# Routing-rank matmuls rebuilt on prefix sums, attention biases split into three bf16 rows, and the second normalisation's vector instruction

A Trainium2 kernel in raw Bass, reviewed for correctness before it was run.

## The reference

~~~python
import numpy as np
import jax
import jax.numpy as jnp
def _softmax(x, axis=-1):
    return jax.nn.softmax(x, axis=axis)
def _gelu(x):
    return jax.nn.gelu(x, approximate=True)
def _silu(x):
    return jax.nn.silu(x)
def _sigmoid(x):
    return jax.nn.sigmoid(x)
def _layernorm(x, axis=-1, eps=1e-05):
    m = jnp.mean(x, axis=axis, keepdims=True)
    v = jnp.var(x, axis=axis, keepdims=True)
    return (x - m) / jnp.sqrt(v + eps)
def _scatter_add(tgt, idx, src, axis=0):
    return tgt.at[idx].add(src)
def _segment_sum(src, seg, n):
    return jax.ops.segment_sum(src, seg, n)
kernel_name = 'mk_macaron_d1_jaxref_r8_d97eaf'
def setup_inputs(seed: int=0):
    np.random.seed(seed)
    _w = jnp.asarray
    def _L0_attn_setup():
        import jax, jax.numpy as jnp
        import numpy as np
        HIDDEN = 128
        TILE = 128
        key = jax.random.key(seed)
        ks = jax.random.split(key, 9)
        B, S, D = (2, 512, HIDDEN)
        s = 1.0 / np.sqrt(D)
        return {'batch': jax.random.normal(ks[0], (B, S, D), jnp.float32), 'Wq': jax.random.normal(ks[1], (D, D), jnp.float32) * s, 'bq': jax.random.normal(ks[2], (D,), jnp.float32) * 0.01, 'Wk': jax.random.normal(ks[3], (D, D), jnp.float32) * s, 'bk': jax.random.normal(ks[4], (D,), jnp.float32) * 0.01, 'Wv': jax.random.normal(ks[5], (D, D), jnp.float32) * s, 'bv': jax.random.normal(ks[6], (D,), jnp.float32) * 0.01, 'Wo': jax.random.normal(ks[7], (D, D), jnp.float32) * s, 'bo': jax.random.normal(ks[8], (D,), jnp.float32) * 0.01}
    _L0_attn_in = _L0_attn_setup()
    def _L0_ffn_setup():
        import jax, jax.numpy as jnp
        import numpy as np
        TOP_K = 2
        E = 8
        D = 128
        F = 256
        B, S = (2, 128)
        key = jax.random.key(seed)
        ks = jax.random.split(key, 8)
        sc = 0.02
        return {'x_bsD': jax.random.normal(ks[0], (B, S, D), dtype=jnp.float32), 'router_DE': jax.random.normal(ks[1], (D, E), dtype=jnp.float32) * sc, 'w_in_shared_FD': jax.random.normal(ks[2], (F, D), dtype=jnp.float32) * sc, 'w_out_shared_DF': jax.random.normal(ks[3], (D, F), dtype=jnp.float32) * sc, 'w_swiglu_FD': jax.random.normal(ks[4], (F, D), dtype=jnp.float32) * sc, 'w_in_eDF': jax.random.normal(ks[5], (E, D, F), dtype=jnp.float32) * sc, 'w_swiglu_eDF': jax.random.normal(ks[6], (E, D, F), dtype=jnp.float32) * sc, 'w_out_eFD': jax.random.normal(ks[7], (E, F, D), dtype=jnp.float32) * sc}
    _L0_ffn_in = _L0_ffn_setup()
    _d = {'L0_attn_batch': _L0_attn_in['batch'], 'L0_attn_Wq': _L0_attn_in['Wq'], 'L0_attn_bq': _L0_attn_in['bq'], 'L0_attn_Wk': _L0_attn_in['Wk'], 'L0_attn_bk': _L0_attn_in['bk'], 'L0_attn_Wv': _L0_attn_in['Wv'], 'L0_attn_bv': _L0_attn_in['bv'], 'L0_attn_Wo': _L0_attn_in['Wo'], 'L0_attn_bo': _L0_attn_in['bo'], 'L0_ffn_router_DE': _L0_ffn_in['router_DE'], 'L0_ffn_w_in_shared_FD': _L0_ffn_in['w_in_shared_FD'], 'L0_ffn_w_out_shared_DF': _L0_ffn_in['w_out_shared_DF'], 'L0_ffn_w_swiglu_FD': _L0_ffn_in['w_swiglu_FD'], 'L0_ffn_w_in_eDF': _L0_ffn_in['w_in_eDF'], 'L0_ffn_w_swiglu_eDF': _L0_ffn_in['w_swiglu_eDF'], 'L0_ffn_w_out_eFD': _L0_ffn_in['w_out_eFD']}
    _x0 = _d['L0_attn_batch']
    _d['L0_attn_batch'] = jax.random.normal(jax.random.fold_in(jax.random.key(seed), 1), (16, 512, 128), dtype=_x0.dtype)
    del _x0
    return _d
def reference(L0_attn_batch, L0_attn_Wq, L0_attn_bq, L0_attn_Wk, L0_attn_bk, L0_attn_Wv, L0_attn_bv, L0_attn_Wo, L0_attn_bo, L0_ffn_router_DE, L0_ffn_w_in_shared_FD, L0_ffn_w_out_shared_DF, L0_ffn_w_swiglu_FD, L0_ffn_w_in_eDF, L0_ffn_w_swiglu_eDF, L0_ffn_w_out_eFD):
    def _L0_attn_ref(batch, Wq, bq, Wk, bk, Wv, bv, Wo, bo):
        import jax, jax.numpy as jnp
        import numpy as np
        HIDDEN = 128
        TILE = 128
        B, S, D = batch.shape
        scale = 1.0 / np.sqrt(D)
        T = S // TILE
        q = batch @ Wq.T + bq
        k = batch @ Wk.T + bk
        v = batch @ Wv.T + bv
        k_t = k.reshape(B, T, TILE, D)
        v_t = v.reshape(B, T, TILE, D)
        scores = jnp.einsum('bqd,btkd->btqk', q, k_t) * scale
        w = jax.nn.softmax(scores, axis=-1)
        out = jnp.einsum('btqk,btkd->bqd', w, v_t)
        norm = w.sum(axis=-1).sum(axis=1)[..., None]
        out = out / (norm + 1e-06)
        return out @ Wo.T + bo
    def _L0_ffn_ref(x_bsD, router_DE, w_in_shared_FD, w_out_shared_DF, w_swiglu_FD, w_in_eDF, w_swiglu_eDF, w_out_eFD):
        import jax, jax.numpy as jnp
        import numpy as np
        TOP_K = 2
        E = 8
        D = 128
        F = 256
        B, S = (2, 128)
        b, s, d = x_bsD.shape
        x_aD = x_bsD.reshape(-1, d)
        a = x_aD.shape[0]
        scores_aE = x_aD @ router_DE
        topv_aK, topi_aK = jax.lax.top_k(scores_aE, TOP_K)
        masked_aE = jnp.full_like(scores_aE, -jnp.inf)
        masked_aE = masked_aE.at[jnp.arange(a)[:, None], topi_aK].set(topv_aK)
        gates_Ea = jax.nn.sigmoid(masked_aE.astype(jnp.float32)).astype(x_aD.dtype).T
        routed_in_EaD = x_aD[None, :, :] * gates_Ea[:, :, None]
        routed_in_EaD = jax.lax.stop_gradient(routed_in_EaD)
        mid_EaF = jnp.einsum('ead,edf->eaf', routed_in_EaD, w_in_eDF)
        sw_EaF = jnp.einsum('ead,edf->eaf', routed_in_EaD, w_swiglu_eDF)
        h_EaF = jax.nn.silu(mid_EaF) * sw_EaF
        out_EaD = jnp.einsum('eaf,efd->ead', h_EaF, w_out_eFD)
        shared_aF = jax.nn.silu(x_aD @ w_in_shared_FD.T) * (x_aD @ w_swiglu_FD.T)
        shared_out_aD = jax.lax.stop_gradient(shared_aF @ w_out_shared_DF.T)
        out_aD = shared_out_aD + jnp.sum(out_EaD, axis=0)
        return out_aD.reshape(b, s, d)
    x = L0_attn_batch
    x = x + 0.5 * _L0_ffn_ref(_layernorm(x, axis=-1), L0_ffn_router_DE, L0_ffn_w_in_shared_FD, L0_ffn_w_out_shared_DF, L0_ffn_w_swiglu_FD, L0_ffn_w_in_eDF, L0_ffn_w_swiglu_eDF, L0_ffn_w_out_eFD)
    x = x + _L0_attn_ref(_layernorm(x, axis=-1), L0_attn_Wq, L0_attn_bq, L0_attn_Wk, L0_attn_bk, L0_attn_Wv, L0_attn_bv, L0_attn_Wo, L0_attn_bo)
    x = x + 0.5 * _L0_ffn_ref(_layernorm(x, axis=-1), L0_ffn_router_DE, L0_ffn_w_in_shared_FD, L0_ffn_w_out_shared_DF, L0_ffn_w_swiglu_FD, L0_ffn_w_in_eDF, L0_ffn_w_swiglu_eDF, L0_ffn_w_out_eFD)
    return x
_drawn_inputs = setup_inputs
def setup_inputs(seed=0):
    import zlib
    import numpy as np
    out = dict(_drawn_inputs(seed))
    spreads = {}
    factors = {'L0_attn_bq': 8.0,
     'L0_attn_bk': 8.0,
     'L0_attn_bv': 5.242,
     'L0_attn_bo': 5.433,
     'L0_ffn_router_DE': 8.0,
     'L0_ffn_w_in_shared_FD': 6.836,
     'L0_ffn_w_out_shared_DF': 6.76,
     'L0_ffn_w_swiglu_FD': 6.826,
     'L0_ffn_w_in_eDF': 8.0,
     'L0_ffn_w_swiglu_eDF': 8.0,
     'L0_ffn_w_out_eFD': 8.0}
    for name, (base, spread) in spreads.items():
        noise = np.random.default_rng([zlib.crc32(name.encode()), seed]).standard_normal(out[name].shape)
        drawn = base * np.exp(spread * noise) if base else spread * noise
        out[name] = jnp.asarray(drawn.astype(out[name].dtype))
    for name, factor in factors.items():
        out[name] = (out[name] * factor).astype(out[name].dtype)
    return out
~~~

## The kernel before

This version passed the check below.

Parts that the change does not touch are left out, as marked.

~~~python
from contextlib import ExitStack
import concourse.bass as bass
from concourse import mybir
F32 = mybir.dt.float32
F32R = mybir.dt.float32r
BF16 = mybir.dt.bfloat16
I32 = mybir.dt.int32
U32 = mybir.dt.uint32
ACT = mybir.ActivationFunctionType
ALU = mybir.AluOpType
AXX = mybir.AxisListType.X
P = 128
BT = 4
TOPK = 2
EPS = 1e-5
ds = bass.ds
class Steps:
    def __init__(self, eng, sem, n=0):
        self.eng, self.sem, self.n = eng, sem, n
    def did(self, ins):
        ins.then_inc(self.sem, 1)
        self.n += 1
# ... lines 23 to 27 left out
def macaron(nc, batch, wq, bq, wk, bk, wv, bv, wo, bo, router, w_in_sh, w_out_sh, w_sw_sh,
            w_in_e, w_sw_e, w_out_e, out):
    B, S, D = batch.shape
    E, _, F = w_in_e.shape
    N = B * S
    T = N // P
    NB = T // BT
    W = BT * P
    G = S // P
    FC = F // P
    assert D == P and S == W and FC == 2 and E == 8
    CAP = N + 2 * P
    SLOTS = 8
    XB = 10
    NT = TOPK * T // 2 + E - 1
    NW = -(-NT // SLOTS)
    NTAB = NW * SLOTS
    DUMMY = 8
    assert NTAB - TOPK * T // 2 <= DUMMY
    AT_DEST, AT_GATE = D, D + 1
    ROW = D + 2
    PADS = TOPK * N
    SCALE = float(D) ** -0.5
    SENT = BT * TOPK * 16
    RB = 4
    AB = 3
    YBUFS = 4
    EARLY = 3
    WOVEN = 6
    LATE = EARLY + WOVEN
    GROUPS = [(0, 1), (1, 4), (4, 8), (8, 12), (12, 16)]
    LAST_OF = {hi - 1: g for g, (lo, hi) in enumerate(GROUPS)}
    FIRST_OF = {lo: g for g, (lo, hi) in enumerate(GROUPS)}
    x_t = batch.rearrange("b (j p) d -> p (b j) d", p=P)
    out_t = out.rearrange("b (j p) d -> p (b j) d", p=P)
    pairs = nc.dram_tensor("pairs", [E * CAP + DUMMY * 2 * P, ROW], F32).ap()
    results = nc.dram_tensor("results", [PADS + (E + DUMMY) * 2 * P, D], F32).ap()
    results_t = results[0:PADS, :].rearrange("(k t p) d -> p k t d", k=TOPK, p=P)
    with ExitStack() as ctx:
        def sb(name, shape, dt=F32, mem=ctx):
            return mem.enter_context(nc.sbuf_tensor(name, shape, dt))
        def sem(name):
            return ctx.enter_context(nc.semaphore(name))
        def sems(name, n):
            return [sem(f"{name}{i}") for i in range(n)]
        bank = [ctx.enter_context(nc.psum_tensor(f"bank{i}", [P, 512], F32)) for i in range(8)]
        X = sb("X", [P, T, D])
        XTR = sb("XTR", [P, N])
        WE = sb("WE", [P, E * 4 * F], F32R)
        WOE = sb("WOE", [P, E * FC * D])
        SHH = sb("SHH", [P, 2 * F], F32R)
        SHL = sb("SHL", [P, 2 * F], F32R)
        WOS = sb("WOS", [P, FC, D])
        WT = sb("WT", [P, 3, D])
        RT = sb("RT", [P, E])
        bq_s = sb("bq_s", [P, 1])
        bk_s = sb("bk_s", [P, 1])
        bias2 = sb("bias2", [2, 2, D], F32R)
        one2 = sb("one2", [2, P], F32R)
        ident = sb("ident", [P, P])
        before = sb("before", [P, P], BF16)
        ones = sb("ones", [P, P], BF16)
        expert_no = sb("expert_no", [P, E])
        region = sb("region", [P, E])
        next_row = sb("next_row", [P, E])
        dest = sb("dest", [P, TOPK, T], I32)
        pad_rows = sb("pad_rows", [P, 2 * E, ROW])
        pad_at = sb("pad_at", [1, E], I32)
        eps_c = sb("eps_c", [P, 1])
        ints = sb("ints", [P, E * 2], I32)
        tile_no = sb("tile_no", [1, NTAB])
# ... lines 99 to 109 left out
        tbl_s = sb("tbl", [1, NTAB, E])
        SC = sb("SC", [P, BT, E])
        TOP = sb("TOP", [P, 2, BT, 8])
        TOPI = sb("TOPI", [P, BT, 8], U32)
        TNH = sb("TNH", [P, 2, BT, TOPK])
        HOT = sb("HOT", [P, BT, TOPK, E])
        HOTB = sb("HOTB", [P, BT, E], BF16)
        RANK = sb("RANK", [P, BT, E])
        PICK = sb("PICK", [P, BT, TOPK, E])
        POS = sb("POS", [P, RB, BT, TOPK], U32)
        vec = sem("vector_steps")
        act_s = sem("scalar_steps")
        pool_s = sem("pool_steps")
        k = dict((n, sem(n)) for n in (
            "router_loaded weights_loaded small_loaded bias_loaded prep_turned prep_split prep_folded prep_done consts "
            "table_done pads_known pads_written padded "
            "std1 stats1 normed xt_turned xt_copied xt_split scored topped gate_raw gated picked ranked "
            "rank_taken pay1 pay2 placed up0 up1 silu0 silu1 hid0 hid1 down shared_added xt_high weights_high "
            "half_added xs_scaled xs_turned xs_high xs_low e_weights e_up0 e_up1 e_silu e_hid e_down e_out "
# ... lines 129 to 145 left out
        def x_block(b):
            return X[:, BT * b:BT * b + BT, :]
        def x_tile(b, j):
            return X[:, BT * b + j:BT * b + j + 1, :]
        def chunk(ap, j):
            return ap[:, j * P:(j + 1) * P]
        block = ctx.enter_context(nc.Block())
        vec_at = [0]
        def pe_rank(pe, n, to):
            pe.wait_ge(k["picked"], n + 1)
            if n:
                pe.wait_ge(k["rank_taken"], n)
            rk = to[:, 64:64 + BT * E]
            hot = HOTB[:, :, :].rearrange("p j e -> p (j e)")
            pe.matmul(rk, before[:, :], hot, start=True, stop=False)
            for s in range(1, BT):
                pe.matmul(rk[:, s * E:], ones[:, :], hot[:, 0:(BT - s) * E], start=False, stop=(s == BT - 1))
            tot = to[:, 64 + BT * E:64 + (BT + 1) * E]
            for j in range(BT):
                mm = pe.matmul(tot, ones[:, :], hot[:, j * E:(j + 1) * E], start=(j == 0), stop=(j == BT - 1))
            mm.then_inc(k["ranked"], 1)
        def pe_turn(pe, n, pay, to):
            pe.wait_ge(k["normed"], n + 1)
            for j in range(BT):
                mm = pe.transpose(chunk(to, j), pay[:, 0, j, 0:D], ident[:, :])
            mm.then_inc(k["xt_turned"], 1)
        def pe_score(pe, n, xt):
# ... lines 173 to 178 left out
        def dve_top(dve, st, n):
# ... lines 180 to 182 left out
            for j in range(BT):
                ins = dve.max(TOP[:, n % 2, j, :], SC[:, j, :])
            ins.then_inc(k["topped"], 1)
        def dve_pick(dve, st, n):
            dve.wait_ge(k["topped"], n + 1)
            for j in range(BT):
                ins = dve.max_index(TOPI[:, j, :], TOP[:, n % 2, j, :], SC[:, j, :])
            st.did(ins)
            st.settle()
            st.did(dve.tensor_tensor(HOT[:, :, :, :],
                                     TOPI[:, :, 0:TOPK].unsqueeze(3).to_broadcast([P, BT, TOPK, E]),
                                     expert_no[:, :].unsqueeze(1).unsqueeze(1).to_broadcast([P, BT, TOPK, E]),
                                     ALU.is_equal))
            st.settle()
            dve.tensor_tensor(HOTB[:, :, :], HOT[:, :, 0, :], HOT[:, :, 1, :], ALU.add).then_inc(k["picked"], 1)
        def dve_place(dve, st, n, buf, ranks):
            dve.wait_ge(k["ranked"], n + 1)
            st.did(dve.tensor_tensor(RANK[:, :, :], ranks[:, 64:64 + BT * E].rearrange("p (j e) -> p j e", e=E),
                                     next_row[:, :].unsqueeze(1).to_broadcast([P, BT, E]), ALU.add))
            st.settle()
            dve.tensor_tensor(next_row[:, :], ranks[:, 64 + BT * E:64 + (BT + 1) * E], next_row[:, :], ALU.add)\
                .then_inc(k["rank_taken"], 1)
            st.did(dve.tensor_tensor(PICK[:, :, :, :], HOT[:, :, :, :],
                                     RANK[:, :, :].unsqueeze(2).to_broadcast([P, BT, TOPK, E]), ALU.mult))
            st.settle()
            with nc.allow_low_precision(reason="row numbers: whole, below 2^24"):
                dve.tensor_reduce(POS[:, buf, :, :], PICK[:, :, :, :], AXX, ALU.add).then_inc(k["placed"], 1)
        def pool_scatter(pool, n, buf, pay, sent):
            pool.wait_ge(k["pay1"], n + 1)
            pool.wait_ge(k["gated"], n + 1)
            pool.wait_ge(k["placed"], n + 1)
            for j in range(BT):
                for c in range(TOPK):
                    pool.indirect_dma_start(pairs, bass.IndirectOffsetOnAxis(ap=POS[:, buf, j, c:c + 1], axis=0),
                                            pay[:, c, j, :], None).then_inc(sent, 16)
        def dve_table_ends(dve, st, ffn):
            dve.wait_ge(k["rank_taken"], NB * (ffn + 1))
# ... lines 220 to 273 left out
        with ExitStack() as mem:
            PAY = sb("PAY1", [P, RB, TOPK, BT, ROW], mem=mem)
            XT1 = XTR[:, 0:RB * W].rearrange("p (r w) -> p r w", r=RB)
            XTH = sb("XTH1", [P, RB, W], F32R, mem=mem)
            XTL = sb("XTL1", [P, RB, W], F32R, mem=mem)
            SSG = sb("SSG1", [P, FC, W], mem=mem)
            HID = sb("HID1", [P, 3, FC * W], mem=mem)
            stage = sb("stage", [P, E * 2 * F], mem=mem)
            wst = sb("wst", [P, 6, D], mem=mem)
            wqo = sb("wqo", [P, 4, D], mem=mem)
            SHT = sb("SHT", [P, 2 * F], mem=mem)
            bv2 = sb("bv2", [P, 2], mem=mem)
            bias_in = sb("bias_in", [2, 2, D], mem=mem)
            bias_hi = sb("bias_hi", [2, 2, D], F32R, mem=mem)
            bias_lo = sb("bias_lo", [2, 2, D], mem=mem)
            spare_a = sb("spare_a", [P, len(GROUPS)], mem=mem)
            ST = sb("ST1", [P, T, 6], mem=mem)
            MV = sb("MV1", [P, T, 2], mem=mem)
            SD = sb("SD1", [P, T], mem=mem)
            RST = sb("RST1", [P, T], mem=mem)
            @block.sync
# ... lines 295 to 314 left out
                             w_out_e.rearrange("e (c p) d -> p e c d", p=P)).then_inc(k["weights_loaded"], 16)
                sp.wait_ge(k["weights_loaded"], 48)
                sp_pad(sp, 0)
            @block.gpsimd
            def _(pool):
                st = Steps(pool, pool_s)
                for m, v in ((ident, 0.0), (before, 1.0), (ones, 1.0), (eps_c, EPS)):
                    ins = pool.memset(m[tuple(slice(None) for _ in m.shape)], v)
                    if m is not eps_c:
                        st.did(ins)
                ins.then_inc(k["prep_done"], 1)
                st.settle()
                st.did(pool.affine_select(out=ident[:, :], in_=ident[:, :], compare_op=ALU.not_equal, fill=1.0,
                                          base=0, pattern=[[-1, P]], channel_multiplier=1))
                st.did(pool.affine_select(out=before[:, :], in_=before[:, :], compare_op=ALU.is_gt, fill=0.0,
                                          base=0, pattern=[[1, P]], channel_multiplier=-1))
                st.did(pool.iota(ints[:, E:2 * E], pattern=[[1, E]], base=0, channel_multiplier=0))
# ... lines 332 to 337 left out
                st.settle()
                pool.memset(pad_rows[:, :, :], 0.0).then_inc(k["prep_done"], 1)
                pool.wait_ge(k["prep_done"], 2)
                st.did(pool.iota(ints[:, :], pattern=[[P, 2 * E]], base=PADS + 2 * E * P, channel_multiplier=1))
                st.settle()
                pool.tensor_copy(pad_rows[:, :, D:D + 1].bitcast(I32), ints[:, :].unsqueeze(2)).then_inc(k["consts"], 1)
                st.did(pool.memset(upto[:, :, :], 1.0))
                st.did(pool.iota(tile_i[:, :], pattern=[[1, NTAB]], base=0, channel_multiplier=0))
# ... lines 346 to 351 left out
                def second(n):
                    b, j = n // BT, n % BT
                    if j == 0:
                        pool.wait_ge(k["normed"], b + 1)
                    pool.tensor_copy(PAY[:, b % RB, 1, j, 0:D], PAY[:, b % RB, 0, j, 0:D]).then_inc(k["pay1"], 1)
                def scatter(n, c):
                    b, j = n // BT, n % BT
# ... lines 359 to 363 left out
                    pool.indirect_dma_start(
                        pairs, bass.IndirectOffsetOnAxis(ap=POS[:, b % RB, j, c:c + 1], axis=0),
                        PAY[:, b % RB, c, j, :], None).then_inc(scattered1[b % RB], 16)
                second(0)
                for n in range(NB * BT):
# ... lines 369 to 372 left out
                    if n == 2 * BT - 1:
                        pool.wait_ge(k["pads_written"], 16)
                        st.did(pool.iota(ints[:, :], pattern=[[P, 2 * E]], base=PADS, channel_multiplier=1))
                        st.settle()
                        pool.tensor_copy(pad_rows[:, :, D:D + 1].bitcast(I32), ints[:, :].unsqueeze(2))\
                            .then_inc(k["consts"], 1)
            @block.scalar
            def _(act):
                act.dma_start(RT[:, :], router).then_inc(k["router_loaded"], 16)
                for n in range(2):
                    act.dma_start(bv2[:, n:n + 1], bv.rearrange("(d a) -> d a", a=1)).then_inc(k["bias_loaded"], 16)
                    act.dma_start(bias_in[n:n + 1, 1, :], bo.rearrange("(a d) -> a d", a=1)).then_inc(k["bias_loaded"], 16)
                act.dma_start(bq_s[:, :], bq.rearrange("(d a) -> d a", a=1)).then_inc(k["bias_loaded"], 16)
                act.dma_start(bk_s[:, :], bk.rearrange("(d a) -> d a", a=1)).then_inc(k["bias_loaded"], 16)
                def deviation(g):
                    lo, hi = BT * GROUPS[g][0], BT * GROUPS[g][1]
                    act.wait_ge(k["stats1"], GROUPS[g][1])
                    act.activation(SD[:, lo:hi], MV[:, lo:hi, 1], ACT.Sqrt, bias=eps_c[:, :]).then_inc(k["std1"], 1)
                    act.activation(spare_a[:, g:g + 1], eps_c[:, :], ACT.Silu)
                def copy(b):
                    act.wait_ge(k["xt_turned"], b + 1)
# ... lines 394 to 403 left out
                       .then_inc(k["gate_raw"], 1)
                def silu(b, c):
                    act.wait_ge(k[f"up{c}"], b + 1)
                    act.activation(SSG[:, c, :], bank[2 + 2 * c][:, :], ACT.Silu).then_inc(k[f"silu{c}"], 1)
                act.wait_ge(k["prep_done"], 2)
                deviation(0)
                act.wait_ge(k["bias_loaded"], 6 * 16)
                act.activation(bq_s[:, :], bq_s[:, :], ACT.Copy, scale=SCALE).then_inc(act_s, 1)
                for i in range(-2, NB):
                    if 0 <= i + 1 < NB:
                        high(i + 1)
                    if i + 5 >= GROUPS[1][1] and i + 5 in LAST_OF:
                        deviation(LAST_OF[i + 5])
# ... lines 417 to 431 left out
            def _(dve):
                st = Steps(dve, vec)
                def moments(b):
# ... lines 435 to 440 left out
                    for j in range(BT):
                        ins = dve.bn_aggr(MV[:, BT * b + j, :], ST[:, BT * b + j, :])
                    ins.then_inc(k["stats1"], 1)
                def inverse(g):
                    lo, hi = BT * GROUPS[g][0], BT * GROUPS[g][1]
# ... lines 446 to 448 left out
                def norm(b):
# ... lines 450 to 453 left out
                    for j in range(BT):
                        t = BT * b + j
                        ins = dve.tensor_scalar(PAY[:, b % RB, 0, j:j + 1, 0:D], x_tile(b, j), MV[:, t, 0:1],
                                                RST[:, t:t + 1], ALU.subtract, ALU.mult)
                    ins.then_inc(k["normed"], 1)
                def gate(b):
                    dve.wait_ge(k["gate_raw"], b + 1)
                    dve.tensor_copy(PAY[:, b % RB, :, :, AT_DEST:AT_DEST + 1].bitcast(I32),
                                    dest[:, :, BT * b:BT * b + BT].unsqueeze(3))
                    dve.tensor_scalar(PAY[:, b % RB, :, :, AT_GATE:AT_GATE + 1],
                                      TNH[:, b % 2, :, :].rearrange("p j c -> p c j").unsqueeze(3),
                                      0.5, 0.5, ALU.mult, ALU.add).then_inc(k["gated"], 1)
                def low(b):
                    dve.wait_ge(k["xt_high"], b + 1)
                    if b >= RB:
                        dve.wait_ge(k["up1"], b - RB + 1)
                    dve.tensor_tensor(XTL[:, b % RB, :], XT1[:, b % RB, :], XTH[:, b % RB, :].bitcast(F32),
                                      ALU.subtract).then_inc(k["xt_split"], 1)
                def product(b, c):
                    dve.wait_ge(k[f"silu{c}"], b + 1)
                    dve.tensor_tensor(HID[:, b % 3, c * W:(c + 1) * W], bank[3 + 2 * c][:, :], SSG[:, c, :], ALU.mult)\
                       .then_inc(k[f"hid{c}"], 1)
                def add(b):
                    dve.wait_ge(k["down"], b + 1)
                    dve.scalar_tensor_tensor(out=x_block(b), in0=bank[6][:, :].rearrange("p (j d) -> p j d", d=D),
                                             scalar=0.5, in1=x_block(b), op0=ALU.mult, op1=ALU.add)\
                       .then_inc(k["shared_added"], 1)
                def shared_weights():
# ... lines 482 to 488 left out
                    st.settle()
                    dve.tensor_tensor(SHL[:, :], SHT[:, :], SHH[:, :].bitcast(F32), ALU.subtract)\
                       .then_inc(k["prep_split"], 1)
                def value_weights():
                    dve.wait_ge(k["prep_folded"], 1)
                    st.did(dve.tensor_copy(WT[:, 2, :], bank[5][:, 0:D]))
                    dve.wait_ge(k["bias_loaded"], 6 * 16)
                    dve.tensor_copy(bias_in[:, 0, :], bank[5][0:2, D:2 * D]).then_inc(k["prep_done"], 1)
                def bias_weights():
                    dve.wait_ge(k["prep_done"], 3)
                    st.did(dve.tensor_copy(one2[:, :], ones[0:2, :]))
                    st.settle()
                    st.did(dve.tensor_copy(bias_hi[:, :, :], bias_in[:, :, :]))
                    st.settle()
                    st.did(dve.tensor_tensor(bias_lo[:, :, :], bias_in[:, :, :], bias_hi[:, :, :].bitcast(F32),
                                             ALU.subtract))
                    st.settle()
                    st.did(dve.tensor_scalar(bias_lo[:, :, :], bias_lo[:, :, :], ident[0:2, 1:2], None, ALU.mult))
                    st.settle()
                    st.did(dve.scalar_tensor_tensor(out=bias2[:, :, :], in0=bias_hi[:, :, :].bitcast(F32),
                                                    scalar=ident[0:2, 0:1], in1=bias_lo[:, :, :],
                                                    op0=ALU.mult, op1=ALU.add))
                    st.settle()
                def weights_low(part):
                    dve.wait_ge(k["weights_high"], 1)
                    two = slice(part * E // 4, (part + 1) * E // 4)
                    we = WE[:, :].rearrange("p (e h f) -> p e h f", e=E, h=2)[:, two, :, :]
                    st.did(dve.tensor_tensor(we[:, :, 1, :], stage[:, :].rearrange("p (e f) -> p e f", e=E)[:, two, :],
                                             we[:, :, 0, :].bitcast(F32), ALU.subtract))
                moments(0)
                for i in range(-2, NB + 3):
# ... lines 520 to 524 left out
                    if 0 <= i + 1 < NB:
                        if i + 1 == 0:
                            dve.wait_ge(k["prep_done"], 2)
                        dve_top(dve, st, i + 1)
                        dve_pick(dve, st, i + 1)
# ... lines 530 to 554 left out
            def _(pe):
                def up(b, c):
                    if b == 0:
                        if c == 0:
                            pe.wait_ge(k["prep_split"], 1)
                        else:
                            pe.wait_ge(k["prep_done"], 3)
                    pe.wait_ge(k["xt_split"], b + 1)
                    if b:
# ... lines 564 to 585 left out
                def turn_weights():
                    pe.wait_ge(k["small_loaded"], 7 * 16)
                    for c in range(4):
                        pe.transpose(chunk(bank[2], c), wst[:, c, :], ident[:, :])
                    for n, at in ((0, 0), (1, 1), (3, 2)):
                        pe.transpose(chunk(bank[3], at), wqo[:, n, :], ident[:, :])
                    for c in range(FC):
                        mm = pe.transpose(chunk(bank[4], c), wst[:, 4 + c, :], ident[:, :])
                    mm.then_inc(k["prep_turned"], 1)
                def fold_weights():
                    pe.wait_ge(k["bias_loaded"], 6 * 16)
                    pe.wait_ge(k["prep_split"], 1)
                    pe.matmul(bank[5][:, 0:D], wqo[:, 2, :], WT[:, 2, :], start=True, stop=True)
                    pe.matmul(bank[5][0:2, D:2 * D], bv2[:, :], WT[:, 2, :], start=True, stop=True)\
                      .then_inc(k["prep_folded"], 1)
                pe.wait_ge(pool_s, 5)
                for i in range(-2, NB + 3):
                    if 0 <= i < NB:
                        if i == 0:
                            pe.wait_ge(k["prep_done"], 2)
                        pe_rank(pe, i, bank[7])
                    if 0 <= i - 3 < NB:
# ... lines 608 to 658 left out
        def dve_shared_step(dve, i, lo, hi, KH, KL, SSG, HID):
            if lo <= i + 2 < hi:
                b = i + 2
                dve.wait_ge(k["xt_high"], NB - WOVEN + b + 1)
                dve.tensor_tensor(KL[:, b % 2, :], XTR[:, W * b:W * (b + 1)], KH[:, b % 2, :].bitcast(F32),
                                  ALU.subtract).then_inc(k["kept_split"], 1)
            if lo <= i + 1 < hi:
                b = i + 1
# ... lines 667 to 675 left out
        def experts(ffn):
            done = NT * ffn
            with ExitStack() as own:
                mem = ctx if ffn else own
                XS = sb(f"XS{ffn}", [P, XB, 2, ROW], mem=mem)
                YO = sb(f"YO{ffn}", [P, XB, 2, D], mem=mem)
                XG = sb(f"XG{ffn}", [P, 2, 2, D], mem=mem)
                XSH = sb(f"XSH{ffn}", [P, 2, 2 * P], F32R, mem=mem)
                XSL = sb(f"XSL{ffn}", [P, 2, 2 * P], F32R, mem=mem)
                WX = sb(f"WX{ffn}", [P, 2, 2, 2 * F], F32R, mem=mem)
                SG = sb(f"SG{ffn}", [P, 2, FC * 2 * P], mem=mem)
                HT = sb(f"HT{ffn}", [P, 2, FC * 2 * P], mem=mem)
                halves = 2 * WOVEN if ffn else 0
                ALL = NT + halves
# ... lines 690 to 728 left out
                def _(dve):
# ... lines 730 to 741 left out
                    def low(n):
                        dve.wait_ge(k["xs_high"], past + n + 1)
                        x = half_x(n) if is_half(n) else bank[tile_at[n] % 2][:, 0:2 * P]
                        dve.tensor_tensor(XSL[:, n % 2, :], x, XSH[:, n % 2, :].bitcast(F32),
                                          ALU.subtract).then_inc(k["xs_low"], 1)
                    def half_add(n):
                        b, h = half_of(n)
# ... lines 749 to 770 left out
                def _(pool):
                    for i in range(NT):
                        u = slot(i)
                        pool.wait_ge(k["e_out"], done + i + 1)
                        for j in range(2):
                            pool.indirect_dma_start(
                                results, bass.IndirectOffsetOnAxis(ap=XS[:, u, j, AT_DEST:AT_DEST + 1].bitcast(U32), axis=0),
                                YO[:, u, j, :], None).then_inc(y_sent[u], 16)
                @block.sync
                def _(sp):
# ... lines 781 to 889 left out
        with ExitStack() as mem:
            PAY = sb("PAY2", [P, AB, TOPK, BT, ROW], mem=mem)
            Y2 = sb("Y2", [P, 2, TOPK, BT, D], mem=mem)
            AN = sb("AN", [P, 2, BT, D], mem=mem)
            AXT = sb("AXT", [P, 2, W], mem=mem)
            QT = sb("QT", [P, 2, W], mem=mem)
            KT = sb("KT", [P, 2, W], mem=mem)
            V = sb("V", [P, 2, G, D], mem=mem)
            PR = sb("PR", [P, 2, BT, W], mem=mem)
            PT = sb("PT", [P, 2, W], mem=mem)
            NM = sb("NM", [P, 2, BT, G], mem=mem)
            SUM = sb("SUM", [P, 2, BT, G], mem=mem)
            WR = sb("WR", [P, BT, G], mem=mem)
            WS = sb("WS", [P, BT, G], mem=mem)
            WN = sb("WN", [P, BT, 1], mem=mem)
            WG = sb("WG", [P, BT, G], mem=mem)
            SA = sb("SA", [P, BT, 6], mem=mem)
            MA = sb("MA", [P, 4, BT, 2], mem=mem)
            LA = sb("LA", [P, BT], mem=mem)
            RA = sb("RA", [P, 4, BT], mem=mem)
            NA = sb("NA", [P, 4, BT], mem=mem)
            SR = sb("SR", [P, BT, 6], mem=mem)
            MR = sb("MR", [P, 4, BT, 2], mem=mem)
            LR = sb("LR", [P, BT], mem=mem)
            RR = sb("RR", [P, 4, BT], mem=mem)
            GE = sb("GE", [P, 2, BT, TOPK], mem=mem)
            KH = sb("KHa", [P, EARLY, W], F32R, mem=mem)
            KL = sb("KLa", [P, EARLY, W], F32R, mem=mem)
            SSG = sb("SSGa", [P, FC, W], mem=mem)
            EARLY_BANKS = ((4, 5), (0, 6))
            HID = Y2[:, :, :, :, :].rearrange("p b c j d -> p b (c j d)")
# ... lines 921 to 932 left out
            def _(pool):
# ... lines 934 to 949 left out
                def scatter(b, j):
# ... lines 951 to 955 left out
                    for c in range(TOPK):
                        pool.indirect_dma_start(pairs, bass.IndirectOffsetOnAxis(ap=POS[:, b % AB, j, c:c + 1], axis=0),
                                                PAY[:, b % AB, c, j, :], None).then_inc(scattered2[b % AB], 16)
                for i in range(-8, NB):
                    if 0 <= i < NB:
# ... lines 961 to 973 left out
            def _(dve):
                st = Steps(dve, vec, vec_at[0])
                dve.wait_ge(k["table_done"], 1)
                def moments_a(b):
# ... lines 978 to 982 left out
                    for j in range(BT):
                        ins = dve.bn_aggr(MA[:, b % 4, j, :], SA[:, j, :])
                    ins.then_inc(k["a_stats"], 1)
                def shift(b):
                    dve.wait_ge(k["a_rstd"], b + 1)
                    dve.scalar_tensor_tensor(out=NA[:, b % 4, :], in0=MA[:, b % 4, :, 0], scalar=-1.0, in1=RA[:, b % 4, :],
                                             op0=ALU.mult, op1=ALU.mult).then_inc(k["a_shift"], 1)
                def maximum(b, a):
                    dve.wait_ge(s_made[a], b + 1)
                    dve.tensor_reduce(NM[:, b % 2, a, :], bank[4 + a % 2][:, :].rearrange("p (g c) -> p g c", c=P),
                                      AXX, ALU.max, negate=True).then_inc(m_ready[a], 1)
                def weigh(b):
                    for a in range(BT):
# ... lines 996 to 1018 left out
                def moments_r(b):
# ... lines 1020 to 1024 left out
                    for j in range(BT):
                        ins = dve.bn_aggr(MR[:, b % 4, j, :], SR[:, j, :])
                    ins.then_inc(k["r_stats"], 1)
                def norm(b):
                    dve.wait_ge(k["r_rstd"], b + 1)
                    if b >= AB:
                        dve.wait_ge(scattered2[b % AB], SENT * (b // AB))
                    for j in range(BT):
                        ins = dve.tensor_scalar(PAY[:, b % AB, 0, j:j + 1, 0:D], x_tile(b, j), MR[:, b % 4, j, 0:1],
                                                RR[:, b % 4, j:j + 1], ALU.subtract, ALU.mult)
                    ins.then_inc(k["normed"], 1)
                def top(b):
                    dve_top(dve, st, NB + b)
                def pick(b):
                    dve_pick(dve, st, NB + b)
                def gate(b):
                    dve.wait_ge(k["gate_raw"], NB + b + 1)
                    st.did(dve.tensor_scalar(GE[:, b % 2, :, :], GE[:, b % 2, :, :], 1.0, None, ALU.add))
                    st.settle()
                    dve.reciprocal(PAY[:, b % AB, :, :, AT_GATE:AT_GATE + 1],
                                   GE[:, b % 2, :, :].rearrange("p j c -> p c j").unsqueeze(3)).then_inc(k["gated"], 1)
                def place(b):
                    dve_place(dve, st, NB + b, b % AB, bank[1])
                def early_low(b):
                    dve.wait_ge(k["xt_high"], NB + b + 1)
                    dve.tensor_tensor(KL[:, b, :], XTR[:, W * b:W * (b + 1)], KH[:, b, :].bitcast(F32),
                                      ALU.subtract).then_inc(k["kept_split"], 1)
                def early_product(b, c):
                    dve.wait_ge(k[f"silu{c}"], NB + b + 1)
                    dve.tensor_tensor(HID[:, b % 2, c * W:(c + 1) * W], bank[EARLY_BANKS[c][1]][:, :], SSG[:, c, :],
                                      ALU.mult).then_inc(k[f"hid{c}"], 1)
                def early_add(b):
                    dve.wait_ge(k["down"], NB + b + 1)
# ... lines 1058 to 1107 left out
            def _(act):
                act.preload_act_table_set("natural_log_exp_and_others")
                def deviation_a(b):
                    act.wait_ge(k["a_stats"], b + 1)
                    act.activation(LA[:, :], MA[:, b % 4, :, 1], ACT.Ln, bias=eps_c[:, :]).then_inc(k["a_log"], 1)
                    if b >= 4:
                        act.wait_ge(k["a_normed"], b - 3)
                    act.wait_ge(k["a_log"], b + 1)
                    act.activation(RA[:, b % 4, :], LA[:, :], ACT.Exp, scale=-0.5).then_inc(k["a_rstd"], 1)
                def normalise(b):
# ... lines 1118 to 1120 left out
                    for j in range(BT):
                        ins = act.activation(AN[:, b % 2, j, :], X[:, BT * b + j, :], ACT.Identity,
                                             bias=NA[:, b % 4, j:j + 1], scale=RA[:, b % 4, j:j + 1])
                    ins.then_inc(k["a_normed"], 1)
                def copy_turned(b):
                    act.wait_ge(k["a_turned"], b + 1)
# ... lines 1127 to 1148 left out
                def exps(b, a):
# ... lines 1150 to 1152 left out
                    for g in range(G):
                        ins = act.activation(PR[:, b % 2, a, g * P:(g + 1) * P], chunk(bank[4 + a % 2], g),
                                             ACT.Exp, bias=NM[:, b % 2, a, g:g + 1],
                                             accum_out=SUM[:, b % 2, a, g:g + 1])
                    ins.then_inc(probs_ready[a], 1)
                def copy_probs(b, a):
                    act.wait_ge(p_turned[a], b + 1)
# ... lines 1160 to 1164 left out
                def deviation_r(b):
                    act.wait_ge(k["r_stats"], b + 1)
                    act.activation(LR[:, :], MR[:, b % 4, :, 1], ACT.Ln, bias=eps_c[:, :]).then_inc(k["r_log"], 1)
                    if b >= 4:
                        act.wait_ge(k["normed"], NB + b - 3)
                    act.wait_ge(k["r_log"], b + 1)
                    act.activation(RR[:, b % 4, :], LR[:, :], ACT.Exp, scale=-0.5).then_inc(k["r_rstd"], 1)
                def copy_kept(b):
                    act.wait_ge(k["xt_turned"], NB + b + 1)
# ... lines 1174 to 1226 left out
            def _(pe):
# ... lines 1228 to 1238 left out
                def key(b):
# ... lines 1240 to 1244 left out
                    elif b:
                        pe.wait_ge(k["k_ready"], b)
                    pe.matmul(bank[3][:, :], WT[:, 1, :], AXT[:, b % 2, :], start=True, stop=True)\
                      .then_inc(k["k_made"], 1)
                def value(b):
                    pe.wait_ge(k["a_copied"], b + 1)
                    if b + 1 < NB:
                        pe.wait_ge(k["k_ready"], b + 2)
                    else:
                        pe.wait_ge(k["xt_copied"], NB + b - 2)
                    pe.matmul(bank[3][:, :].rearrange("p (j d) -> p j d", d=D), one2[:, :],
                              bias2[:, 0:1, :].to_broadcast([2, BT, D]), start=True, stop=False)
                    for j in range(BT):
                        mm = pe.matmul(chunk(bank[3], j), AXT[:, b % 2, j * P:(j + 1) * P], WT[:, 2, :],
                                       start=False, stop=(j == BT - 1))
                    mm.then_inc(k["v_made"], 1)
                def score(b, a):
                    pe.wait_ge(k["q_ready"], b + 1)
# ... lines 1263 to 1267 left out
                    pe.matmul(bank[4 + a % 2][:, :], QT[:, b % 2, a * P:(a + 1) * P], KT[:, b % 2, :],
                              start=True, stop=True).then_inc(s_made[a], 1)
                def turn_probs(b, a):
                    pe.wait_ge(scaled[a // 2], b + 1)
# ... lines 1272 to 1275 left out
                    for g in range(G):
                        mm = pe.transpose(chunk(bank[6 + a % 2], g), PR[:, b % 2, a, g * P:(g + 1) * P], ident[:, :])
                    mm.then_inc(p_turned[a], 1)
                def out_bias(b):
                    if b:
                        pe.wait_ge(k["updated"], b)
                    pe.matmul(bank[2][:, :].rearrange("p (j d) -> p j d", d=D), one2[:, :],
                              bias2[:, 1:2, :].to_broadcast([2, BT, D]), start=True, stop=False)
                def attend(b, a):
                    pe.wait_ge(k["v_ready"], b + 1)
                    pe.wait_ge(p_copied[a], b + 1)
                    for g in range(G):
                        mm = pe.matmul(chunk(bank[2], a), PT[:, a % 2, g * P:(g + 1) * P], V[:, b % 2, g, :],
                                       start=False, stop=(a == BT - 1 and g == G - 1))
                    mm.then_inc(av_made[a], 1)
                def turn_kept(b):
# ... lines 1292 to 1366 left out
        KH = sb("KHf", [P, 2, W], F32R)
        KL = sb("KLf", [P, 2, W], F32R)
        experts(1)
        with ExitStack() as mem:
            YF = sb("YF", [P, YBUFS, TOPK, BT, D], mem=mem)
            SSG = sb("SSGf", [P, FC, W], mem=mem)
            HID = sb("HIDf", [P, 2, FC * W], mem=mem)
# ... lines 1374 to 1390 left out
            def _(pool):
                for b in range(NB):
                    pool.wait_ge(yf_loaded[b % YBUFS], 32 * (b // YBUFS + 1))
                    pool.tensor_tensor(YF[:, b % YBUFS, 0, :, :], YF[:, b % YBUFS, 0, :, :], YF[:, b % YBUFS, 1, :, :],
                                       ALU.add).then_inc(k["summed"], 1)
            @block.tensor
            def _(pe):
# ... lines 1398 to 1417 left out
_INS = ["L0_attn_batch", "L0_attn_Wq", "L0_attn_bq", "L0_attn_Wk", "L0_attn_bk", "L0_attn_Wv", "L0_attn_bv",
        "L0_attn_Wo", "L0_attn_bo", "L0_ffn_router_DE", "L0_ffn_w_in_shared_FD", "L0_ffn_w_out_shared_DF",
        "L0_ffn_w_swiglu_FD", "L0_ffn_w_in_eDF", "L0_ffn_w_swiglu_eDF", "L0_ffn_w_out_eFD"]
def kernel(**inputs):
# ... lines 1422 to 1426 left out
    for name in _INS:
        a = np.ascontiguousarray(inputs[name])
        arrays[name] = a
        args.append(nc.dram_tensor(name, a.shape, mybir.dt.from_np(a.dtype), kind="ExternalInput").ap())
    shape = arrays["L0_attn_batch"].shape
    args.append(nc.dram_tensor("out", shape, F32, kind="ExternalOutput").ap())
# ... lines 1433 to 1436 left out
~~~

## The change

The rank step replaces eight small matmuls per block with two. The vector engine builds running sums of the one-hot choices in `CUMB`, and a zero-padded `HOTB` lets ranks and block totals come out of one accumulation group. The value and output biases are held as three bf16 rows that add up to the fp32 value, so the bias matmul runs in bf16 against the existing `ones` and needs no float32r copies. The second router normalisation uses `scalar_tensor_tensor` with a broadcast reciprocal deviation, which keeps that step out of the two-port mode that shuts out GpSimd.

~~~diff
--- before.py
+++ after.py
@@ -81,10 +81,9 @@
         WT = sb("WT", [P, 3, D])
         RT = sb("RT", [P, E])
         bq_s = sb("bq_s", [P, 1])
         bk_s = sb("bk_s", [P, 1])
-        bias2 = sb("bias2", [2, 2, D], F32R)
-        one2 = sb("one2", [2, P], F32R)
+        bias3 = sb("bias3", [3, 2, D], BF16)
         ident = sb("ident", [P, P])
         before = sb("before", [P, P], BF16)
         ones = sb("ones", [P, P], BF16)
         expert_no = sb("expert_no", [P, E])
@@ -112,9 +111,10 @@
         TOP = sb("TOP", [P, 2, BT, 8])
         TOPI = sb("TOPI", [P, BT, 8], U32)
         TNH = sb("TNH", [P, 2, BT, TOPK])
         HOT = sb("HOT", [P, BT, TOPK, E])
-        HOTB = sb("HOTB", [P, BT, E], BF16)
+        HOTB = sb("HOTB", [P, BT + 2, E], BF16)
+        CUMB = sb("CUMB", [P, BT, E], BF16)
         RANK = sb("RANK", [P, BT, E])
         PICK = sb("PICK", [P, BT, TOPK, E])
         POS = sb("POS", [P, RB, BT, TOPK], U32)
         vec = sem("vector_steps")
@@ -154,17 +154,12 @@
         def pe_rank(pe, n, to):
             pe.wait_ge(k["picked"], n + 1)
             if n:
                 pe.wait_ge(k["rank_taken"], n)
-            rk = to[:, 64:64 + BT * E]
-            hot = HOTB[:, :, :].rearrange("p j e -> p (j e)")
-            pe.matmul(rk, before[:, :], hot, start=True, stop=False)
-            for s in range(1, BT):
-                pe.matmul(rk[:, s * E:], ones[:, :], hot[:, 0:(BT - s) * E], start=False, stop=(s == BT - 1))
-            tot = to[:, 64 + BT * E:64 + (BT + 1) * E]
-            for j in range(BT):
-                mm = pe.matmul(tot, ones[:, :], hot[:, j * E:(j + 1) * E], start=(j == 0), stop=(j == BT - 1))
-            mm.then_inc(k["ranked"], 1)
+            pe.matmul(to[:, 64:64 + (BT + 1) * E], before[:, :], HOTB[:, 1:BT + 2, :].rearrange("p j e -> p (j e)"),
+                      start=True, stop=False)
+            pe.matmul(to[:, 64 + E:64 + (BT + 1) * E], ones[:, :], CUMB[:, :, :].rearrange("p j e -> p (j e)"),
+                      start=False, stop=True).then_inc(k["ranked"], 1)
         def pe_turn(pe, n, pay, to):
             pe.wait_ge(k["normed"], n + 1)
             for j in range(BT):
                 mm = pe.transpose(chunk(to, j), pay[:, 0, j, 0:D], ident[:, :])
@@ -193,9 +188,13 @@
                                      TOPI[:, :, 0:TOPK].unsqueeze(3).to_broadcast([P, BT, TOPK, E]),
                                      expert_no[:, :].unsqueeze(1).unsqueeze(1).to_broadcast([P, BT, TOPK, E]),
                                      ALU.is_equal))
             st.settle()
-            dve.tensor_tensor(HOTB[:, :, :], HOT[:, :, 0, :], HOT[:, :, 1, :], ALU.add).then_inc(k["picked"], 1)
+            st.did(dve.tensor_tensor(HOTB[:, 1:BT + 1, :], HOT[:, :, 0, :], HOT[:, :, 1, :], ALU.add))
+            st.settle()
+            st.did(dve.tensor_tensor(CUMB[:, :, :], HOTB[:, 1:BT + 1, :], HOTB[:, 0:BT, :], ALU.add))
+            st.settle()
+            dve.tensor_tensor(CUMB[:, 2:BT, :], CUMB[:, 2:BT, :], CUMB[:, 0:BT - 2, :], ALU.add).then_inc(k["picked"], 1)
         def dve_place(dve, st, n, buf, ranks):
             dve.wait_ge(k["ranked"], n + 1)
             st.did(dve.tensor_tensor(RANK[:, :, :], ranks[:, 64:64 + BT * E].rearrange("p (j e) -> p j e", e=E),
                                      next_row[:, :].unsqueeze(1).to_broadcast([P, BT, E]), ALU.add))
@@ -281,12 +280,12 @@
             stage = sb("stage", [P, E * 2 * F], mem=mem)
             wst = sb("wst", [P, 6, D], mem=mem)
             wqo = sb("wqo", [P, 4, D], mem=mem)
             SHT = sb("SHT", [P, 2 * F], mem=mem)
-            bv2 = sb("bv2", [P, 2], mem=mem)
-            bias_in = sb("bias_in", [2, 2, D], mem=mem)
-            bias_hi = sb("bias_hi", [2, 2, D], F32R, mem=mem)
-            bias_lo = sb("bias_lo", [2, 2, D], mem=mem)
+            bv3 = sb("bv3", [P, 3], mem=mem)
+            bias_in = sb("bias_in", [3, 2, D], mem=mem)
+            bias_part = sb("bias_part", [3, 3, 2, D], BF16, mem=mem)
+            bias_mask = sb("bias_mask", [3, 2, 2, D], mem=mem)
             spare_a = sb("spare_a", [P, len(GROUPS)], mem=mem)
             ST = sb("ST1", [P, T, 6], mem=mem)
             MV = sb("MV1", [P, T, 2], mem=mem)
             SD = sb("SD1", [P, T], mem=mem)
@@ -317,9 +316,9 @@
                 sp_pad(sp, 0)
             @block.gpsimd
             def _(pool):
                 st = Steps(pool, pool_s)
-                for m, v in ((ident, 0.0), (before, 1.0), (ones, 1.0), (eps_c, EPS)):
+                for m, v in ((ident, 0.0), (before, 1.0), (ones, 1.0), (HOTB, 0.0), (eps_c, EPS)):
                     ins = pool.memset(m[tuple(slice(None) for _ in m.shape)], v)
                     if m is not eps_c:
                         st.did(ins)
                 ins.then_inc(k["prep_done"], 1)
@@ -378,10 +377,10 @@
                             .then_inc(k["consts"], 1)
             @block.scalar
             def _(act):
                 act.dma_start(RT[:, :], router).then_inc(k["router_loaded"], 16)
-                for n in range(2):
-                    act.dma_start(bv2[:, n:n + 1], bv.rearrange("(d a) -> d a", a=1)).then_inc(k["bias_loaded"], 16)
+                for n in range(3):
+                    act.dma_start(bv3[:, n:n + 1], bv.rearrange("(d a) -> d a", a=1)).then_inc(k["bias_loaded"], 16)
                     act.dma_start(bias_in[n:n + 1, 1, :], bo.rearrange("(a d) -> a d", a=1)).then_inc(k["bias_loaded"], 16)
                 act.dma_start(bq_s[:, :], bq.rearrange("(d a) -> d a", a=1)).then_inc(k["bias_loaded"], 16)
                 act.dma_start(bk_s[:, :], bk.rearrange("(d a) -> d a", a=1)).then_inc(k["bias_loaded"], 16)
                 def deviation(g):
@@ -406,9 +405,9 @@
                     act.wait_ge(k[f"up{c}"], b + 1)
                     act.activation(SSG[:, c, :], bank[2 + 2 * c][:, :], ACT.Silu).then_inc(k[f"silu{c}"], 1)
                 act.wait_ge(k["prep_done"], 2)
                 deviation(0)
-                act.wait_ge(k["bias_loaded"], 6 * 16)
+                act.wait_ge(k["bias_loaded"], 8 * 16)
                 act.activation(bq_s[:, :], bq_s[:, :], ACT.Copy, scale=SCALE).then_inc(act_s, 1)
                 for i in range(-2, NB):
                     if 0 <= i + 1 < NB:
                         high(i + 1)
@@ -491,23 +490,26 @@
                        .then_inc(k["prep_split"], 1)
                 def value_weights():
                     dve.wait_ge(k["prep_folded"], 1)
                     st.did(dve.tensor_copy(WT[:, 2, :], bank[5][:, 0:D]))
-                    dve.wait_ge(k["bias_loaded"], 6 * 16)
-                    dve.tensor_copy(bias_in[:, 0, :], bank[5][0:2, D:2 * D]).then_inc(k["prep_done"], 1)
+                    dve.wait_ge(k["bias_loaded"], 8 * 16)
+                    dve.tensor_copy(bias_in[:, 0, :], bank[5][0:3, D:2 * D]).then_inc(k["prep_done"], 1)
                 def bias_weights():
                     dve.wait_ge(k["prep_done"], 3)
-                    st.did(dve.tensor_copy(one2[:, :], ones[0:2, :]))
+                    for n in range(3):
+                        st.did(dve.tensor_copy(bias_part[:, n, :, :], bias_in[:, :, :]))
+                        st.settle()
+                        if n < 2:
+                            st.did(dve.tensor_tensor(bias_in[:, :, :], bias_in[:, :, :], bias_part[:, n, :, :], ALU.subtract))
+                            st.settle()
+                    st.did(dve.tensor_scalar(bias_mask[:, 0, :, :], bias_part[:, 0, :, :], ident[0:3, 0:1], None, ALU.mult))
                     st.settle()
-                    st.did(dve.tensor_copy(bias_hi[:, :, :], bias_in[:, :, :]))
+                    st.did(dve.scalar_tensor_tensor(out=bias_mask[:, 1, :, :], in0=bias_part[:, 1, :, :],
+                                                    scalar=ident[0:3, 1:2], in1=bias_mask[:, 0, :, :],
+                                                    op0=ALU.mult, op1=ALU.add))
                     st.settle()
-                    st.did(dve.tensor_tensor(bias_lo[:, :, :], bias_in[:, :, :], bias_hi[:, :, :].bitcast(F32),
-                                             ALU.subtract))
-                    st.settle()
-                    st.did(dve.tensor_scalar(bias_lo[:, :, :], bias_lo[:, :, :], ident[0:2, 1:2], None, ALU.mult))
-                    st.settle()
-                    st.did(dve.scalar_tensor_tensor(out=bias2[:, :, :], in0=bias_hi[:, :, :].bitcast(F32),
-                                                    scalar=ident[0:2, 0:1], in1=bias_lo[:, :, :],
+                    st.did(dve.scalar_tensor_tensor(out=bias3[:, :, :], in0=bias_part[:, 2, :, :],
+                                                    scalar=ident[0:3, 2:3], in1=bias_mask[:, 1, :, :],
                                                     op0=ALU.mult, op1=ALU.add))
                     st.settle()
                 def weights_low(part):
                     dve.wait_ge(k["weights_high"], 1)
@@ -592,14 +594,14 @@
                     for c in range(FC):
                         mm = pe.transpose(chunk(bank[4], c), wst[:, 4 + c, :], ident[:, :])
                     mm.then_inc(k["prep_turned"], 1)
                 def fold_weights():
-                    pe.wait_ge(k["bias_loaded"], 6 * 16)
+                    pe.wait_ge(k["bias_loaded"], 8 * 16)
                     pe.wait_ge(k["prep_split"], 1)
                     pe.matmul(bank[5][:, 0:D], wqo[:, 2, :], WT[:, 2, :], start=True, stop=True)
-                    pe.matmul(bank[5][0:2, D:2 * D], bv2[:, :], WT[:, 2, :], start=True, stop=True)\
+                    pe.matmul(bank[5][0:3, D:2 * D], bv3[:, :], WT[:, 2, :], start=True, stop=True)\
                       .then_inc(k["prep_folded"], 1)
-                pe.wait_ge(pool_s, 5)
+                pe.wait_ge(pool_s, 6)
                 for i in range(-2, NB + 3):
                     if 0 <= i < NB:
                         if i == 0:
                             pe.wait_ge(k["prep_done"], 2)
@@ -1029,10 +1031,12 @@
                     dve.wait_ge(k["r_rstd"], b + 1)
                     if b >= AB:
                         dve.wait_ge(scattered2[b % AB], SENT * (b // AB))
                     for j in range(BT):
-                        ins = dve.tensor_scalar(PAY[:, b % AB, 0, j:j + 1, 0:D], x_tile(b, j), MR[:, b % 4, j, 0:1],
-                                                RR[:, b % 4, j:j + 1], ALU.subtract, ALU.mult)
+                        ins = dve.scalar_tensor_tensor(out=PAY[:, b % AB, 0, j:j + 1, 0:D], in0=x_tile(b, j),
+                                                       scalar=MR[:, b % 4, j, 0:1],
+                                                       in1=RR[:, b % 4, j:j + 1].unsqueeze(2).to_broadcast([P, 1, D]),
+                                                       op0=ALU.subtract, op1=ALU.mult)
                     ins.then_inc(k["normed"], 1)
                 def top(b):
                     dve_top(dve, st, NB + b)
                 def pick(b):
@@ -1251,10 +1255,10 @@
                     if b + 1 < NB:
                         pe.wait_ge(k["k_ready"], b + 2)
                     else:
                         pe.wait_ge(k["xt_copied"], NB + b - 2)
-                    pe.matmul(bank[3][:, :].rearrange("p (j d) -> p j d", d=D), one2[:, :],
-                              bias2[:, 0:1, :].to_broadcast([2, BT, D]), start=True, stop=False)
+                    pe.matmul(bank[3][:, :].rearrange("p (j d) -> p j d", d=D), ones[0:3, :],
+                              bias3[:, 0:1, :].to_broadcast([3, BT, D]), start=True, stop=False)
                     for j in range(BT):
                         mm = pe.matmul(chunk(bank[3], j), AXT[:, b % 2, j * P:(j + 1) * P], WT[:, 2, :],
                                        start=False, stop=(j == BT - 1))
                     mm.then_inc(k["v_made"], 1)
@@ -1278,10 +1282,10 @@
                     mm.then_inc(p_turned[a], 1)
                 def out_bias(b):
                     if b:
                         pe.wait_ge(k["updated"], b)
-                    pe.matmul(bank[2][:, :].rearrange("p (j d) -> p j d", d=D), one2[:, :],
-                              bias2[:, 1:2, :].to_broadcast([2, BT, D]), start=True, stop=False)
+                    pe.matmul(bank[2][:, :].rearrange("p (j d) -> p j d", d=D), ones[0:3, :],
+                              bias3[:, 1:2, :].to_broadcast([3, BT, D]), start=True, stop=False)
                 def attend(b, a):
                     pe.wait_ge(k["v_ready"], b + 1)
                     pe.wait_ge(p_copied[a], b + 1)
                     for g in range(G):
~~~

## The check

The check is the build for the chip, then a run in the instruction-level simulator with its race detector on. The run must end, and the outputs must be finite and agree with the reference within bounds. The ways it can end:

A. it passes
B. a data race: two accesses to the same memory (SBUF, PSUM or DRAM) that nothing orders, a PSUM bank conflict among them
C. a semaphore race: a wait that different increments can meet, or an increment or clear that is not ordered with a wait and can change what the wait sees
D. deadlock or hang: instructions wait on each other for ever, whether the build finds the cycle, the simulator stops, or the run times out
E. NaN or inf turns up in an output or on the way
F. wrong values: finite, but they differ from the reference by more than the check allows
G. a read of memory that was never written or still holds another tile's data, or an access out of bounds
H. the build refuses the kernel: no space, an operand or instruction that the hardware rules do not allow, or a check of the builder such as low-precision accumulation
I. the chip stops the program with an error

## The review, before the run

**Rank algebra (BT=4, E=8).** `HOTB` has 6 rows, and rows 0 and 5 stay zero. The first matmul takes `HOTB[:, 1:BT + 2, :]`, which is 5 rows or 40 columns. It gives the within-tile ranks in groups 0 to 3 and zero in group 4.

`CUMB` first becomes h0, h1+h0, h2+h1, h3+h2. Then `CUMB[:, 2:BT, :]` adds `CUMB[:, 0:BT - 2, :]`, giving h2+h1+h0 and h3+h2+h1+h0. The two halves are disjoint, so updating in place is safe. The second matmul adds `CUMB` (32 columns) at `64 + E`. Group j then gets the totals of earlier tiles, and group 4 gets the block total that `dve_place` reads at `64 + BT * E`. Values of at most 4 are exact in bf16.

**PSUM bits.** One `start=True` covers all 40 columns, and the second matmul accumulates onto a subset of them with nothing in between. The old code issued two starts in the same bank, so other users of the bank see no new clearing. A stop on part of the region already occurred before.

**HOTB and CUMB ordering.** The Pool memset of `HOTB` is counted by `st.did` and followed by `st.settle()`. The later `pad_rows` memset raises `prep_done` to 2, and DVE waits for that before its first `dve_top`. PE reads row 5 after both `pool_s` and `picked`.

Within `dve_pick`, each dependent pair is separated by `did` and `settle`, and `picked` sits on the last write of `CUMB`. Reuse is ordered by `ranked`: `dve_place(n)` waits for it, and it must precede `dve_pick(n+1)` because `HOT` is also single-buffered.

**Counts.**
- `pool_s`: four memsets now, then `affine_select` of `ident` (5) and `before` (6). PE waits for 6, which is correct.
- `prep_done` still rides on `eps_c`, the last memset of the list.
- `bias_loaded`: 3×2+2 = 8 transfers. All three visible waits say `8 * 16`.
- `vec`: `Steps` counts the extra increments, and the later block starts from `vec_at[0]`.

**Bias split.** All three partitions of `bias_in` hold the same biases: three DMAs for `bo`, and three equal rows of the `bv3` matmul for the folded value bias. Each residual is exact and every in-place subtract is settled. The `ident` columns pick part n on partition n, so `bias3` holds high, middle and low. Storing it as bf16 loses nothing, and the sum carries about 24 bits.

`ones[0:3, :]` and `bias3` are both bf16 with K=3. The broadcast shape matches the old one, and accumulation is in fp32. `bias3` is settled in the first block and read in the attention block. Mixed input dtypes already occur in the `is_equal` instruction.

**Second norm.** `RR[:, b % 4, j:j + 1].unsqueeze(2)` is [P,1,1], broadcast to [P,1,D]. The instruction computes (x − mean)·rstd, the same arithmetic as before. `r_rstd` and `scattered2` still guard its operands. All inputs start at partition 0, so the hang that the Trainium skill's page "VectorE: DVE Perf Modes" ties to SBUF inputs in different quadrants cannot arise.

**Space.** The first block gains about 1540 bytes per partition (`bias_part` 1536, `bias_mask` 2048, less 2048). The permanent set loses about 928. Counting visible tensors, the first block is near 208,012 bytes. The final block of the old version was near 208,812 with the same hidden tensors, and it built.

**Numerics.** Routing inputs change only at rounding level through the bias sum, and that sum should be no worse than the float32r pair.

**Least trusted place.** The hard-coded `pool_s` count deserves the least trust. A wait on `pool_s` in an omitted line would now be met one instruction early. The visible consumers use `prep_done` or the corrected 6. An omitted use of `one2` or `bias2` would stop the build, but both visible uses are converted.

Chances: A 90%, B 3%, C 1%, D 1%, E 0.5%, F 1.5%, G 0.5%, H 2.2%, I 0.3%.

Forecast: A

## The result

The version passed the check. It also gave the right result on a Trainium2 chip.

## Which parts matter

Each of these was run through the same check:

- the change without its part at lines 158 to 197 (from `rk = to[:, 64:64 + BT * E]`) of the kernel before: was refused by the build ("AssertionError: tensor_tensor free size mismatch: AP[0] has 48 elements per partition, AP[1] has 32 elements per partition /   line 1438, in kernel: macaron(nc, *args) /   line 431, in macaron: @block.vector")

## Why

The version passed the check and gave the right result on the chip. The reasons below come from reading the printed lines. Only one leave-out run exists, so every slip named here is not run unless stated.

**Ranks.** Let h0 to h3 be the four tiles' one-hot sums, held in rows 1 to 4 of `HOTB`. The first add makes `CUMB` equal to h0, h1+h0, h2+h1, h3+h2. Adding `CUMB[:, 0:BT - 2, :]` to rows 2 and 3 completes the prefix sums, and those source rows do not overlap the destination.

The second matmul starts at `64 + E`, one group later. Tile j therefore receives the totals of the tiles before it, and group 4 receives the block total that `dve_place` reads at `64 + BT * E`. Starting it at 64 would have added each tile's own total to its ranks.

**PSUM.** The first matmul has `start=True` over 40 columns. The second has `start=False` over the last 32 of them. The Trainium skill's page "PSUM — Partial Sum Buffer" says a start clears the bank's written bits, and that later matmuls add where the bit is set. A second `start=True` would have replaced the in-tile ranks of tiles 1 to 3.

**Zero rows.** The `CUMB` add reads row 0 of `HOTB`, and the first matmul reads row 5. `dve_pick` writes neither. The Pool memset does, and `st.settle()` follows it before `prep_done` reaches 2. DVE waits on that with `dve.wait_ge(k["prep_done"], 2)` before its first pick. Without the memset both rows would be reads of never-written bytes.

**Publishing two buffers with one count.** `picked` rides on the last `CUMB` write. The `HOTB` write is already complete there, because `st.did` and `st.settle()` stand between the two.

**Counts.** Four counted memsets put the two `affine_select` instructions at 5 and 6, and PE waits for 6. Keeping 5 would have dropped `before` from that wait. The printed code orders `before` a second time, however, because PE also waits for `prep_done` 2 ahead of its first `pe_rank`, and the `pad_rows` memset that raises it follows a settle.

For `bias_loaded`, 3×2+2 transfers make 128, and all three printed waits use `8 * 16`. One left at `6 * 16` could be met with transfers still in flight.

**Biases.** Each bf16 part is subtracted from `bias_in` before the next is taken, with a settle after each step. Columns 0 to 2 of `ident` keep part n on partition n, so K=3 against `ones[0:3, :]` sums all three parts in fp32.

**Second norm.** Both forms compute x minus mean, times reciprocal deviation. `r_rstd` and `scattered2` still guard it.

**The leave-out run.** Without the part at lines 158 to 197 the build refused the kernel: 48 elements against 32. That is (BT+2)·E against BT·E, because the old add writes all of the widened `HOTB`. The run shows that the widened `HOTB` does not build with the old add; the new rank code without the widening was not run. It says nothing about ordering or numbers.

The runs do not test the bias split, the norm change or the counts separately. The order of `dve_place` against the next `dve_pick` lies in lines left out.

## On a chip

The chip run settles the values for that run, but no timing is shown, so any gain in speed is open. By the Trainium skill's page "SBUF — State Buffer", a vector instruction with two SBUF inputs contends with a GpSimd instruction that reads SBUF, but not with one that only writes it. The effect of the new norm instruction is therefore not established by anything shown.

## The review in hindsight

The forecast of A was right. The deciding steps were expanding `CUMB` row by row, checking that groups 0 to 4 of the PSUM columns held what `dve_place` reads, and recounting `pool_s` to 6 and `bias_loaded` to 8 transfers.

Two points were weaker. Reuse of `HOTB` and `CUMB` was closed by inference: `dve_place(n)` must precede `dve_pick(n+1)` "because `HOT` is also single-buffered". That is sound for a baseline that passed, but no printed line shows the call order.

The `pool_s` count was named the least trusted place because an omitted line might wait on it, and the printed lines do not settle that. The review did not say, however, that the printed use of `before` has a second guard. `pe.wait_ge(k["prep_done"], 2)` comes before the first `pe_rank`, and the `pad_rows` memset that raises it follows `st.settle()`. The printed use of `before` was therefore ordered even apart from the 6.

## What to carry to other kernels

When a buffer is widened with padding rows, follow every instruction that names the whole buffer. Here the old full-slice add against the widened `HOTB` was refused by the build over 48 against 32 elements. When several small matmuls are merged into one accumulation group, write out what each column receives and which matmul carries the start, because a start clears the written bits of the whole bank in the quadrants it writes.
